# A change to a kernel

A Trainium2 kernel in raw Bass. Each change is traced through the code before it is run; then its result is given, and at the end why.

## The inputs

From the reference program:

~~~python
kernel_name = 'mk_gnn_preln_d2_gnn_r64_61bb0b'
~~~

The reference program's inputs, by name, type and shape:

~~~text
x: float32 [10000, 512]
src: int32 [15000]
dst: int32 [15000]
L0_gnn_W_l: float32 [3, 512, 512]
L0_gnn_W_r: float32 [3, 512, 512]
L0_gnn_b: float32 [3, 512]
L0_gnn_ln_g: float32 [3, 512]
L0_gnn_ln_b: float32 [3, 512]
L1_gnn_Ws_self: float32 [3, 512, 512]
L1_gnn_Ws_neigh: float32 [3, 512, 512]
L1_gnn_bs: float32 [3, 512]
~~~

## The kernel

This version passes the check below. Parts that the changes do not touch are left out, as marked.

~~~python
import concourse.bass as bass
from concourse import mybir
from contextlib import ExitStack
F32 = mybir.dt.float32
F32R = mybir.dt.float32r
BF16 = mybir.dt.bfloat16
I32 = mybir.dt.int32
ALU = mybir.AluOpType
ACT = mybir.ActivationFunctionType
AX = mybir.AxisListType
ds = bass.ds
P = 128
LN_EPS = 1e-5
def build_gnn(nc, x, src, dst, W_l, W_r, b0, ln_g, ln_b, Ws_self, Ws_neigh, b1, out):
# ... lines 15 to 19 left out
    QUAD = 4
# ... lines 21 to 32 left out
    NS = NT + QUAD
# ... lines 34 to 42 left out
    with ctx:
# ... lines 44 to 106 left out
        pos_read_i = sb("pos_read_i", [P, NS], I32)
# ... lines 108 to 160 left out
        gstage = sb("gstage", [P, QUAD], I32)
# ... lines 162 to 190 left out
        pos_ready = sem("pos_ready")
# ... lines 192 to 234 left out
        x_staged = sem("x_staged")
# ... lines 236 to 318 left out
        def is_last(q):
            return isinstance(q, int)
# ... lines 321 to 332 left out
        def rounds_of(eng, q):
            return (eng.value_load(rnd_i[0:1, 0, ds(q, 1)], min_val=0, max_val=K),
                    eng.value_load(rnd_i[0:1, 1, ds(q, 1)], min_val=0, max_val=K * NQ))
        def units_of(eng, t):
            return (eng.value_load(unit_i[0:1, 0, ds(t, 1)], min_val=0, max_val=CH // 2 - 1),
                    eng.value_load(unit_i[0:1, 1, ds(t, 1)], min_val=1, max_val=E // UNIT + 1))
# ... lines 339 to 341 left out
        def _(sp):
            def load_rows(b, row):
                sp.dma_start(row_in[b], x[ds(row, QUAD * P), :].rearrange("(p c) d -> p c d", c=QUAD)).then_inc(a_loaded[b], 16)
            def store_rows(s, b, row):
                wait_alone(sp, a_out, QUAD * (s + 1))
                sp.dma_start(H[0][ds(row, QUAD * P), :].rearrange("(p c) d -> p c d", c=QUAD), row_out[b]).then_inc(a_stored[b], 16)
# ... lines 348 to 383 left out
            def load_tile(l, q, j):
# ... lines 385 to 391 left out
                sp.dma_start(X[:, j, :, :], H[l][ds((QUAD * q + j) * P, P), :]
                             .rearrange("p (c k) -> p c k", c=KC)).then_inc(x_loaded[j], 16)
            def load_x1(q, j):
                wait_alone(sp, out_ready, ((L - 1) * NQ + q) * QUAD + j + 1)
                sp.dma_start(XR[:, j, :], x1_dram[ds((QUAD * q + j) * P, P), :]).then_inc(x1_loaded[j], 16)
            def store_tile(l, q, j):
                n = (l * NQ + q) * QUAD + j
                wait_alone(sp, out_ready, n + 1 + OUT_CREDIT)
                sp.dma_start(H[l + 1][ds((QUAD * q + j) * P, P), :], OUT[:, j, :]).then_inc(out_stored[j], 16)
            def store_x1(q, j):
                wait_alone(sp, x1_ready, QUAD * q + j + 1 + LAG)
                sp.dma_start(x1_dram[ds((QUAD * q + j) * P, P), :], Y[:, j, :]).then_inc(x1_stored[j], 16)
# ... lines 404 to 457 left out
        def _(pool):
# ... lines 459 to 471 left out
            nc.gpsimd.memset(pos_read_i[:, :], 0).then_inc(consts_made, 1)
# ... lines 473 to 479 left out
            for c in range(NT // 2):
                next_of(c)
            pool.wait_ge(quads_ready, 1)
            qh, nh = first_heavy(pool)
            qm, rounds_all = first_multi(pool)
            general = is_general(pool)
            rounds0 = pool.value_load(scal_i[0:1, 6:7], min_val=0, max_val=K - 1)
            plain_quads = pool.value_load(scal_i[0:1, 7:8], min_val=0, max_val=NQ - 1)
            for c in range(NT // 2, NT):
                next_of(c)
            pool.wait_ge(next_loaded, 16 * NT)
            pool.wait_ge(tab_built, 1)
            nexts = ntab[:, :, 8:8 + K]
            nc.gpsimd.tensor_scalar(nexts, nexts, float(-N), None, ALU.add).then_inc(next_link, 1)
            pool.wait_ge(next_link, 1)
            nc.gpsimd.tensor_tensor(nexts, nexts, nvalid[:, :, :], ALU.mult).then_inc(next_link, 1)
            pool.wait_ge(next_link, 2)
            nc.gpsimd.tensor_scalar(nexts, nexts, float(N), None, ALU.add).then_inc(next_link, 1)
            pool.wait_ge(next_link, 3)
            pool.dma_start(node_tab.rearrange("(p c) t -> p (c t)", p=P),
                           ntab[:, :, :].rearrange("p c t -> p (c t)")).then_inc(tab_stored, 16)
            pool.wait_ge(zero_rows, 16 * L)
            with pool.If(general > 0):
                pool.wait_ge(tab_stored, 16)
                pool.wait_ge(edges_loaded, 64)
                for b in range(2):
                    pool.wait_ge(a_stored[b], 16 * (NQ // 2))
                for k in range(4):
                    pool.dma_start(edge_tab.rearrange("(p c) t -> p (c t)", p=P)[:, k * CH:(k + 1) * CH],
                                   zeros[:, :]).then_inc(edge_zeroed, 16)
                with pool.Fori(0, EK // LG) as g:
                    nc.gpsimd.tensor_copy(stage_c[0:EP, :, 0], src_w[:, ds(LG * g, LG)]).then_inc(look_staged, 1)
                    nc.gpsimd.tensor_copy(stage_c[0:EP, :, 1], dst_w[:, ds(LG * g, LG)]).then_inc(look_staged, 1)
                    wait_alone(pool, look_staged, 2 * g + 2)
                    for c in range(LG):
                        for e in range(2):
                            pool.indirect_dma_start(
                                out=looked[:, c, e, :], out_offset=None, in_=node_tab,
                                in_offset=bass.IndirectOffsetOnAxis(ap=stage_c[:, c, e:e + 1], axis=0)).then_inc(look_loaded, 16)
                    wait_alone(pool, look_loaded, 32 * LG * (g + 1))
                    nc.gpsimd.tensor_copy(ctab[:, ds(LG * g, LG), :].rearrange("p a (e t) -> p a e t", e=2),
                                          looked[:, :, :, 0:2]).then_inc(look_done, 1)
                    wait_alone(pool, look_done, g + 1)
                pool.wait_ge(edge_placed, 1)
                pool.wait_ge(edge_zeroed, 64)
                with pool.Fori(0, EK // LG) as g:
                    nc.gpsimd.tensor_copy(stage_pi[:, :], put_i[:, ds(LG * g, LG)]).then_inc(put_staged, 1)
                    nc.gpsimd.tensor_copy(stage_pr[:, :, 0].bitcast(I32), put_r[:, ds(LG * g, LG), 0].bitcast(I32)).then_inc(put_staged, 1)
                    nc.gpsimd.tensor_copy(stage_pr[:, :, 3].bitcast(I32), put_r[:, ds(LG * g, LG), 3].bitcast(I32)).then_inc(put_staged, 1)
                    nc.gpsimd.tensor_copy(stage_pr[:, :, 1:3], put_r[:, ds(LG * g, LG), 1:3]).then_inc(put_staged, 1)
                    wait_alone(pool, put_staged, 4 * g + 4)
                    for c in range(LG):
                        pool.indirect_dma_start(
                            out=edge_tab, out_offset=bass.IndirectOffsetOnAxis(ap=stage_pi[:, c:c + 1], axis=0),
                            in_=stage_pr[:, c, :], in_offset=None, bounds_check=P * CH - 1,
                            oob_is_err=False).then_inc(put_stored, 16)
                    wait_alone(pool, put_stored, 16 * LG * (g + 1))
                pool.dma_start(edges_b[:, :, :].rearrange("p c t -> p (c t)"),
                               edge_tab.rearrange("(p c) t -> p (c t)", p=P)).then_inc(edges_back, 16)
                pool.wait_ge(edges_back, 16)
                pool.wait_ge(tables_ready, 1)
            def stage_table(h):
                pool.wait_ge(tab_stored, 16)
                nc.gpsimd.tensor_copy(tstage[:, :], pos_node_i[:, ds(within(QUAD * (qh + h), 0, NT), QUAD)]
                                      ).then_inc(row_staged, 1)
            def look_table(h, j):
                if j == 0:
                    wait_alone(pool, row_staged, h + 1)
                pool.indirect_dma_start(
                    out=nrow[:, j, :], out_offset=None, in_=node_tab,
                    in_offset=bass.IndirectOffsetOnAxis(ap=tstage[:, j:j + 1], axis=0)).then_inc(row_loaded, 16)
            def keep_table(h):
                four = ds(within(QUAD * (qh + h), 0, NT), QUAD)
                wait_alone(pool, row_loaded, 16 * QUAD * (h + 1))
                nc.gpsimd.tensor_copy(own_t[:, four], nrow[:, :, 2])
                nc.gpsimd.tensor_copy(inv_t[:, four], nrow[:, :, 1])
                nc.gpsimd.tensor_copy(nbr_i[:, :, four].rearrange("p r j -> p j r"), nrow[:, :, 8:8 + K]).then_inc(tabs_done, 1)
                wait_alone(pool, tabs_done, h + 1)
            def table(h):
                stage_table(h)
# ... lines 560 to 573 stand in the diff
                    in_offset=bass.IndirectOffsetOnAxis(ap=gstage[:, j:j + 1], axis=0)).then_inc(x0_loaded[j], 16)
            def neighbours(l):
                return (nbrp_i if l else nbr_i)[:, :, :].rearrange("p r t -> p (r t)")
            def look(q, h):
                nc.gpsimd.tensor_copy(tstage[:, :], nbr_i[:, 0, ds(QUAD * q, QUAD)]).then_inc(pl_staged, 1)
                wait_alone(pool, pl_staged, h + 1)
                for j in range(QUAD):
                    pool.indirect_dma_start(
                        out=nrow[:, j, :], out_offset=None, in_=node_tab,
                        in_offset=bass.IndirectOffsetOnAxis(ap=tstage[:, j:j + 1], axis=0)).then_inc(pl_loaded, 16)
                wait_alone(pool, pl_loaded, 16 * QUAD * (h + 1))
                nc.gpsimd.tensor_copy(nbrp_i[:, 0, ds(QUAD * q, QUAD)], nrow[:, :, 5].bitcast(I32)).then_inc(pl_done, 1)
                wait_alone(pool, pl_done, h + 1)
                with pool.If(q < qm):
                    rounds, past = (rounds0, 0) if isinstance(h, int) else rounds_of(pool, q)
                    with pool.Fori(0, rounds) as k:
                        e = past + k
                        cols = ds(within((k + 1) * NS + QUAD * q, NS, K * NS - QUAD), QUAD)
                        nc.gpsimd.tensor_copy(tstage[:, :], neighbours(0)[:, cols]).then_inc(pm_staged, 1)
                        wait_alone(pool, pm_staged, e + 1)
                        for j in range(QUAD):
                            pool.indirect_dma_start(
                                out=nrow[:, j, :], out_offset=None, in_=node_tab,
                                in_offset=bass.IndirectOffsetOnAxis(ap=tstage[:, j:j + 1], axis=0)).then_inc(pm_loaded, 16)
                        wait_alone(pool, pm_loaded, 16 * QUAD * (e + 1))
                        nc.gpsimd.tensor_copy(neighbours(1)[:, cols], nrow[:, :, 5].bitcast(I32)).then_inc(pm_done, 1)
                        wait_alone(pool, pm_done, e + 1)
            def stage_first(l, q, h):
                nc.gpsimd.tensor_copy(stage_i[:, :], neighbours(l)[:, ds(QUAD * q, QUAD)]).then_inc(g_staged, 1)
                wait_alone(pool, g_staged, l * nh + h + 1)
            def gather_first(l, q, h, j):
                wait_alone(pool, v_ready, QUAD * (l * nh + h) + j + 1)
                pool.indirect_dma_start(
                    out=G[:, j, :], out_offset=None, in_=H[l],
                    in_offset=bass.IndirectOffsetOnAxis(ap=stage_i[:, j:j + 1], axis=0)).then_inc(g_loaded[j], 16)
            def stage_add(l, q, j, k):
                t = within((k + 1) * NS + QUAD * q + j, NS, K * NS - 1)
                nc.gpsimd.tensor_copy(mstage[:, j:j + 1], neighbours(l)[:, ds(t, 1)]).then_inc(acc_staged[j], 1)
            def add_row(l, j, e):
                wait_alone(pool, acc_staged[j], e + 1)
                pool.indirect_dma_start(
                    out=G[:, j, :], out_offset=None, in_=H[l],
                    in_offset=bass.IndirectOffsetOnAxis(ap=mstage[:, j:j + 1], axis=0),
                    compute_op=ALU.add).then_inc(acc_loaded[j], 16)
            def second_neighbour(l, q, h, j, past):
                stage_add(l, q, j, 0)
                wait_alone(pool, g_loaded[j], 16 * (l * nh + h) + 16)
                add_row(l, j, l * rounds_all + past)
            def later_neighbour(l, q, j, past, k):
                e = l * rounds_all + past + k
                wait_alone(pool, acc_loaded[j], 16 * e)
                stage_add(l, q, j, k)
                add_row(l, j, e)
            def later_neighbours(l, q, slots, past, rounds):
                with pool.If(rounds > 1):
                    with pool.Fori(1, rounds) as k:
                        for j in slots:
                            later_neighbour(l, q, j, past, k)
            def sum_done(l, j, past, rounds):
                wait_alone(pool, acc_loaded[j], 16 * (l * rounds_all + past + rounds))
            def firsts(l):
                if l:
                    for j in range(QUAD):
                        wait_alone(pool, g_loaded[j], 16 * l * nh)
                stage_first(l, qh, 0)
            def begin_at_once(l):
                firsts(l)
                for j in range(QUAD):
                    gather_first(l, qh, 0, j)
                with pool.If(rounds0 > 0):
                    for j in range(QUAD):
                        second_neighbour(l, qh, 0, j, 0)
                    with pool.If(rounds0 > 1):
                        with pool.Fori(1, rounds0) as k:
                            for j in range(QUAD):
                                later_neighbour(l, qh, j, 0, k)
            def begun(l):
                with pool.If(rounds0 > 0):
                    for j in range(QUAD):
                        sum_done(l, j, 0, rounds0)
# ... lines 654 to 712 left out
            def gather_units(l, q, h, j):
                if j % 2:
                    return
                with pool.If(general > 0):
# ... lines 717 to 719 left out
                    with pool.Fori(0, units + units_too) as k:
# ... lines 721 to 723 left out
                        nc.gpsimd.tensor_copy(xstage_i[:, :], (edge_row if l else edge_id)[:, ds(2 * u, 2)]).then_inc(xg_staged, 1)
                        nc.gpsimd.tensor_copy(xstage_f[:, :].rearrange("p (a t) -> p a t", a=2),
                                              edge_dw[:, ds(2 * u, 2), :]).then_inc(xg_staged, 1)
# ... lines 727 to 735 left out
            def stage_again(q, j):
                nc.gpsimd.tensor_copy(astage[:, j:j + 1], pos_read_i[:, ds(QUAD * q + j, 1)]).then_inc(y_staged, 1)
# ... lines 738 to 749 left out
                        with pool.If(q > 0):
                            wait_alone(pool, y_loaded[j + 1], 16 * q)
                    stage_again(q, j + 1)
                else:
                    wait_alone(pool, y_loaded[0], 16 * q + 16)
                    stage_again(q + 1, 0)
            for j in range(QUAD):
                pool.sem_inc(x1_stored[j], 16)
            pool.sem_inc(fin_staged, QUAD)
            def stage_out(n, j):
                nc.gpsimd.tensor_copy(astage[:, QUAD + j:QUAD + j + 1], pos_node_i[:, ds(n, 1)]).then_inc(fin_staged, 1)
            def scatter_out(q, j, later):
                n = QUAD * q + j
                if not isinstance(q, int):
                    n = within(n, 0, NT - 1)
                wait_alone(pool, out_ready, (L - 1) * NT + n + 1 + OUT_CREDIT)
                wait_alone(pool, fin_staged, n + 1 + QUAD)
                pool.indirect_dma_start(
                    out=out, out_offset=bass.IndirectOffsetOnAxis(ap=astage[:, QUAD + j:QUAD + j + 1], axis=0),
                    in_=OUT[:, j, :], in_offset=None, bounds_check=N - 1, oob_is_err=False).then_inc(fin_stored[j], 16)
                if j == QUAD - 1:
                    wait_alone(pool, fin_stored[0], 16 * q + 16)
                elif later:
                    wait_alone(pool, fin_stored[j + 1], 16 * q)
                else:
                    with pool.If(q > 0):
                        wait_alone(pool, fin_stored[j + 1], 16 * q)
                stage_out(n + 1, (j + 1) % QUAD)
            def before(q, least):
                return pool.value_load(prev_i[0:1, ds(q, 1)], min_val=least, max_val=NQ - 2)
            def other_work(l, q, j):
                if l == LA - 1:
                    gather_x_again(q, j, False)
                if l == L - 1:
                    with pool.If(q > 0):
                        scatter_out(before(q, 0), j, False)
            def heavy_steps(l):
                if l == 0:
                    for j in range(2):
                        gather_x(qh, j)
                with pool.Fori(0, nh) as h:
                    q = within(qh + h, 0, NQ - 1)
                    after = within(qh + h + 1, 1, NQ)
                    rounds, past = rounds_of(pool, q)
                    rounds_too, past_too = rounds_of(pool, after)
                    with pool.If(h < nh - 1):
                        for j in range(QUAD):
                            wait_alone(pool, g_loaded[j], 16 * (l * nh + h) + 16)
                        stage_first(l, after, h + 1)
                        if l == 0:
                            stage_table(h + 2)
                    for j in range(QUAD):
                        if j < QUAD - 1:
                            with pool.If(rounds > 0):
                                sum_done(l, j + 1, past, rounds)
                            pool.sem_inc(acc_done, 1)
                        if l == 0 and j < 2:
                            gather_x(q, j + 2)
                        gather_units(l, q, h, j)
                        if j == 0:
                            with pool.If(rounds > 0):
                                second_neighbour(l, q, h, QUAD - 1, past)
                                later_neighbours(l, q, (2, 3), past, rounds)
                        with pool.If(h < nh - 1):
                            if l == 0 and j >= 2:
                                gather_x(after, j - 2)
                            gather_first(l, after, h + 1, j)
                            if l == 0:
                                look_table(h + 2, j)
                            if j:
                                with pool.If(rounds_too > 0):
                                    second_neighbour(l, after, h + 1, j - 1, past_too)
                                    if j == QUAD - 1:
                                        later_neighbours(l, after, (0, 1), past_too, rounds_too)
                                        sum_done(l, 0, past_too, rounds_too)
                            if j == QUAD - 1:
                                pool.sem_inc(acc_done, 1)
                                if l == 0:
                                    keep_table(h + 2)
                        other_work(l, q, j)
# ... lines 830 to 835 stand in the diff
                        look(qh, 0)
                    for j in range(QUAD):
                        pool.wait_ge(out_stored[j], 16 * (l * NQ + 1))
                if l == LA - 1:
                    stage_again(0, 0)
                if l == L - 1:
                    stage_out(0, 0)
                if l in (0, LA - 1, L - 1):
                    light_quads(l)
                else:
                    begin_at_once(l)
                    begun(l)
                    if l == 1:
                        with pool.Fori(1, nh) as h:
                            look(within(qh + h, 1, NQ - 1), h)
                if l == 0:
                    pool.wait_ge(tables_ready, 1)
                    units_all = all_units(pool)
                heavy_steps(l)
                if l == L - 1:
                    for j in range(QUAD):
                        scatter_out(NQ - 1, j, True)
            for j in range(QUAD):
                pool.wait_ge(fin_stored[j], 16 * NQ)
        @block.tensor
        def _(pe):
            mm = nc.tensor.matmul
            pe.wait_ge(consts_cast, 1)
            cnt = banks[2][:, 0:2 * NT]
            mm(cnt, zeros[0:EP, 0:P], zeros[0:EP, 0:2 * NT], start=True, stop=False, skip_group_check=True)
            with pe.Fori(0, EC // (2 * CB)) as i:
                for b in range(2):
                    pe.wait_ge(cnt_built, 2 * i + b + 1)
                    for c in range(CB):
                        last = mm(cnt, oh_a[:, b, c, :], oh_b[:, b, c, :, :].rearrange("p a k -> p (a k)"),
                                  start=False, stop=False, skip_group_check=True)
                    last.then_inc(cnt_used, 1)
            mm(cnt, zeros[0:EP, 0:P], zeros[0:EP, 0:2 * NT], start=False, stop=True, skip_group_check=True).then_inc(cnt_done, 1)
            pe.wait_ge(nodes_counted, 1)
            mm(banks[3][:, 0:4], below[:, :], nd[:, 0:4, NT - 1], start=True, stop=True)
            mm(banks[3][:, 4:8], ones[:, :], nd[:, 0:4, NT - 1], start=True, stop=True)
            mm(banks[3][:, 8:9], ones[:, :], nsm[:, 20:21], start=True, stop=True)
            mm(banks[3][:, 9:10], ones[0:EP, :], nsm[0:EP, 21:22], start=True, stop=True)
            mm(banks[3][0:1, 128:256], nsm[:, 22:23], ident[:, :], start=True, stop=True).then_inc(nodes_based, 1)
            def permute():
                perm = banks[1][:, 0:NT]
                mm(perm, zeros[:, 0:P], zeros[:, 0:NT], start=True, stop=False, skip_group_check=True)
                with pe.Fori(0, NQ // 2) as i:
                    for b in range(2):
                        pe.wait_ge(perm_built, 2 * i + b + 1)
                        for c in range(QUAD):
                            last = mm(perm, perm_oh[:, b, c, 0:P], perm_oh[:, b, c, P:], start=False, stop=False,
                                      skip_group_check=True)
                        last.then_inc(perm_used, 1)
                mm(perm, zeros[:, 0:P], zeros[:, 0:NT], start=False, stop=True, skip_group_check=True).then_inc(perm_done, 1)
            def turn_weights():
                pe.wait_ge(w_summed, 1)
                for k in range(8):
                    m, c = k // KC, k % KC
                    if k >= KC:
                        pe.wait_ge(w_copied, k + 1 - KC)
                    for nb in range(KC):
                        last = nc.tensor.transpose(banks[4 + c][:, nb * P:(nb + 1) * P],
                                                   wraw[:, 1 - m, nb, c * P:(c + 1) * P], ident[:, :])
                    last.then_inc(w_turned, 1)
            def turn_next_weights(l, first):
                for k in (first, first + 1):
                    if k == 0:
                        pe.wait_ge(wraw_loaded, 32 * KC * (l + 1))
                    elif k == KC:
                        pe.wait_ge(w_summed, l + 1)
                    if k > 1:
                        pe.wait_ge(w_copied, 8 * l + k - 1)
                    for nb in range(KC):
                        last = nc.tensor.transpose(banks[6 + k % 2][:, nb * P:(nb + 1) * P],
                                                   w_raw(l, k // KC)[:, nb, (k % KC) * P:(k % KC + 1) * P], ident[:, :])
                    last.then_inc(w_turned, 1)
            turn_weights()
            permute()
            pe.wait_ge(quads_ready, 1)
# ... lines 916 to 973 left out
            def heavy_tile(l, q, h, j):
                n = (l * NQ + q) * QUAD + j
                acc = psH[j % 2][:, :]
                weights_next = is_last(q) and l + 1 < LA
# ... lines 978 to 984 left out
                elif not is_last(q):
# ... lines 986 to 995 left out
                elif not is_last(q):
# ... lines 997 to 1004 left out
                            tile(l, q, j)
                pe.wait_ge(w_low, 8 * (l + 1))
                if l == 0:
                    pe.wait_ge(tables_ready, 1)
                    units_all = all_units(pe)
                sum_edges(l, qh, 0, 0)
                turn_v(l, 0, 0)
                for q, h in heavy_quads(pe, qh, others):
                    for j in range(QUAD):
                        heavy_tile(l, q, h, j)
        @block.scalar
        def _(act):
            def split_weights():
                for m in range(2):
                    for c in range(KC):
                        act.wait_ge(w_turned, KC * m + c + 1)
                        if m:
                            act.wait_ge(w_low, c + 1)
                        nc.scalar.activation(wcen[c], banks[4 + c][:, :], ACT.Copy,
                                             accum_out=wsum[:, c:c + 1]).then_inc(w_copied, 1)
                    for c in range(KC):
                        act.wait_ge(w_centred, KC * m + c + 1)
                        nc.scalar.copy(w_part(0, 2 * m)[:, c, :], wcen[c]).then_inc(w_high, 1)
            def copy_next_weights(l, first):
                for k in (first, first + 1):
                    act.wait_ge(w_turned, 8 * l + k + 1)
                    nc.scalar.activation(w_full(l, 1 - k // KC)[:, k % KC, :], banks[6 + k % 2][:, :], ACT.Copy,
                                         accum_out=wsum[:, k:k + 1]).then_inc(w_copied, 1)
            def high_next_weights(l, m, chunks):
                for c in chunks:
                    full = w_full(l, m)[:, c, :]
                    high = w_part(l, 2 * m)[:, c, :]
                    if l < LA:
                        k = KC * (1 - m) + c
                        act.wait_ge(w_mean, 2 + 3 * (l - 1) + (1 if m else 2 + c // 2))
                        nc.scalar.activation(high, full, ACT.Identity, bias=wneg[:, k:k + 1]).then_inc(w_high, 1)
                    else:
                        act.wait_ge(w_summed, l + 1)
                        nc.scalar.copy(high, full).then_inc(w_high, 1)
            act.wait_ge(edges_loaded, 64)
            for k in range(K):
                last = nc.scalar.copy(next_w[:, :, k], src_w[:, k:k + EC])
            last.then_inc(next_built, 1)
            def normalise(i, b, free):
                s = 2 * i + b
                act.wait_ge(a_stats, s + 1)
                nc.scalar.activation(ms[:, b, 0, :], mv[:, b, :, 1], ACT.Sqrt, bias=eps[:, 0:1]).then_inc(a_std, 1)
                act.wait_ge(a_norm, s + 1)
                if free:
                    act.wait_ge(a_stored[b], 16 * i)
                for j in range(QUAD):
                    nc.scalar.activation(row_out[b][:, j, :], row_in[b][:, j, :], ACT.Relu, bias=ms[:, b, 2, j:j + 1],
                                         scale=ms[:, b, 1, j:j + 1]).then_inc(a_out, 1)
            for b in range(2):
                normalise(0, b, False)
            with act.Fori(1, A_MID) as i:
                for b in range(2):
                    normalise(i, b, True)
            split_weights()
            with act.Fori(A_MID, NQ // 2) as i:
                for b in range(2):
                    normalise(i, b, True)
            act.wait_ge(quads_ready, 1)
            qh, nh = first_heavy(act)
            others = other_heavy(act)
            act.sem_inc(out_ready, OUT_CREDIT)
            act.sem_inc(xr_ready, XR_CREDIT)
            act.sem_inc(y_std, LAG)
            act.sem_inc(y_squared, LAG)
            for j in range(QUAD):
                act.sem_inc(out_stored[j], 16)
            def split(l, q, j):
                n = (l * NQ + q) * QUAD + j
                act.wait_ge(xt_ready, n + 1)
                act.wait_ge(h_ready, n + 1 + H_CREDIT - 2)
                nc.scalar.copy(xhi[:, j % 2, :, :].rearrange("p c k -> p (c k)"), psT[j % 2][:, :]).then_inc(xhi_ready, 1)
                if l < LA:
                    if l < LA - 1:
                        act.wait_ge(out_ready, n + 1)
                    else:
# ... lines 1085 to 1090 stand in the diff
                    wait_alone(act, tabs_done, h + 1)
                act.wait_ge(*x_in(l, q, j))
                wait_alone(act, v_ready, hn + 1 + V_CREDIT - T_CREDIT)
                nc.scalar.activation(T[:, j % 2, :], X[:, j, :, :].rearrange("p c k -> p (c k)"), ACT.Copy,
                                     scale=own_t[:, ds(QUAD * q + j, 1)]).then_inc(t_ready, 1)
            def normalise_x1(l, q, j):
                act.wait_ge(y_norm, QUAD * q + j + 1 + LAG)
                act.wait_ge(out_stored[j], 16 * ((LA - 1) * NQ + q) + 16)
                nc.scalar.activation(OUT[:, j, :], Y[:, j, :], ACT.Relu, bias=ystat[:, j, 5:6],
                                     scale=ystat[:, j, 4:5]).then_inc(out_ready, 1)
            def x1_root(l, q, j):
                act.wait_ge(y_mean, QUAD * q + j + 1 + LAG)
                nc.scalar.activation(SQ, Y[:, j, :], ACT.Square, bias=ystat[:, j, 1:2],
                                     accum_out=ystat[:, j, 2:3]).then_inc(y_squared, 1)
                act.wait_ge(y_squared, QUAD * q + j + 1 + LAG)
                nc.scalar.activation(ystat[:, j, 3:4], ystat[:, j, 2:3], ACT.Sqrt,
                                     bias=eps[:, 0:1], scale=1.0 / D).then_inc(y_std, 1)
            def back(l, q, j):
                n = (l * NQ + q) * QUAD + j
                act.wait_ge(hb_ready, n + 1 + HB_CREDIT)
                if l < LA:
                    nc.scalar.activation(SQ, HB[:, j % 2, :], ACT.Square,
                                         accum_out=stat[:, j % 2, 0:1]).then_inc(sq_ready, 1)
                    act.wait_ge(sq_ready, n + 1)
                    nc.scalar.activation(stat[:, j % 2, 1:2], stat[:, j % 2, 0:1], ACT.Sqrt,
                                         bias=eps[:, 0:1], scale=1.0 / D).then_inc(std_ready, 1)
                elif l < L - 1:
                    act.wait_ge(out_stored[j], 16 * (l * NQ + q) + 16)
                    nc.scalar.activation(OUT[:, j, :], HB[:, j % 2, :], ACT.Relu).then_inc(out_ready, 1)
            def split_next(l, q, j):
                if j < QUAD - 1:
                    split(l, q, j + 1)
                elif not is_last(q):
                    split(l, within(q + 1, 1, NQ - 1), 0)
                elif l < L - 1:
                    split(l + 1, 0, 0)
            def lagged(lag, l, q, j, do):
                if j >= lag:
                    do(l, q, j - lag)
                elif is_last(q):
                    do(l, q - 1, QUAD + j - lag)
                else:
                    with act.If(q > 0):
                        do(l, quad_before(q), QUAD + j - lag)
            def tile(l, q, j, h=None):
                weights_next = h is not None and is_last(q) and l < L - 1
                turned_next = weights_next and l + 1 < LA
                if h is None:
                    split_next(l, q, j)
                else:
                    act.wait_ge(v_turned, QUAD * (l * nh + h) + j + 1 + VT_CREDIT)
                    nc.scalar.copy(vhi[:, :, :].rearrange("p c k -> p (c k)"), psVT[:, :]).then_inc(vhi_ready, 1)
                    if turned_next and j == 0:
                        copy_next_weights(l + 1, 0)
                    if j < QUAD - 1:
                        own_part(l, q, h, j + 1)
                    elif not is_last(q):
                        own_part(l, within(q + 1, 1, NQ - 1), h + 1, 0)
                if l == LA - 1:
                    lagged(3, l, q, j, x1_root)
                if l < L - 1:
                    lagged(1, l, q, j, back)
                if weights_next and j > 1:
                    high_next_weights(l + 1, 0, (2 * j - 4, 2 * j - 3))
                if h is not None:
                    split_next(l, q, j)
                if l == LA - 1:
                    lagged(4, l, q, j, normalise_x1)
                if turned_next and j < QUAD - 1:
                    copy_next_weights(l + 1, 2 * j + 2)
# ... lines 1161 to 1166 stand in the diff
                        for j in range(QUAD):
                            tile(l, q, j)
                own_part(l, qh, 0, 0)
                for q, h in heavy_quads(act, qh, others):
                    for j in range(QUAD):
                        tile(l, q, j, h)
                if l < L - 1:
                    back(l, NQ - 1, QUAD - 1)
                if l == LA - 1:
                    for j in range(QUAD):
                        normalise_x1(l, NQ - 1, j)
                        if j < QUAD - 1:
                            x1_root(l, NQ - 1, j + 1)
        @block.vector
        def _(dve):
            v = nc.vector
            chain = [0]
            def link(ins):
                chain[0] += 1
                ins.then_inc(dve_chain, 1)
                dve.wait_ge(dve_chain, chain[0])
            def bc_in(ap, n):
                return ap.unsqueeze(2).broadcast_to([ap.shape[0], ap.shape[1], n])
            def bc_out(ap, n):
                return ap.unsqueeze(1).broadcast_to([ap.shape[0], n, ap.shape[1]])
            dve.wait_ge(consts_made, N_CONSTS)
            v.tensor_copy(nid[:, :], nid_i[:, :])
            v.tensor_copy(iota_b[:, :], iota_i[:, 0:P])
            v.tensor_copy(iota[:, :], iota_i[:, :])
            link(v.tensor_copy(diff[:, :], diff_i[:, :]))
            v.tensor_scalar(ident[:, :], diff[:, :], 0.0, None, ALU.is_equal)
            v.tensor_scalar(rank1[:, :], iota[:, 0:K], 1.0, None, ALU.add)
            v.tensor_scalar(real[:, :], nid[:, :], float(N), None, ALU.is_lt)
            v.tensor_scalar(below[:, :], diff[:, :], 0.0, None, ALU.is_gt).then_inc(consts_cast, 1)
            sf, df, af, bf, ns_e, self_e, e1, e2, snf, dnf = (e_f[:, k, :] for k in range(10))
            dve.wait_ge(edges_loaded, 64)
            v.tensor_copy(sf, src_w[:, 0:EC])
            link(v.tensor_copy(df, dst_w[:, 0:EC]))
            link(v.tensor_scalar(e1, df, 1.0 / NT, 0.5 / NT - 0.5, ALU.mult, ALU.add))
            link(v.tensor_copy(e_i[:, :], e1))
            v.tensor_tensor(self_b[:, :], sf, df, ALU.is_equal)
            link(v.tensor_copy(af, e_i[:, :]))
            v.tensor_tensor(self_e, sf, df, ALU.is_equal)
            link(v.scalar_tensor_tensor(bf, af, -float(NT), df, ALU.mult, ALU.add))
            link(v.tensor_scalar(e1, bf, float(NT), None, ALU.is_ge))
            link(v.scalar_tensor_tensor(e1, bf, 0.0, e1, ALU.is_lt, ALU.subtract))
            v.tensor_tensor(da_b[:, :], af, e1, ALU.subtract)
            link(v.scalar_tensor_tensor(db_b[:, :], e1, float(NT), bf, ALU.mult, ALU.add))
            def count_step(i, b):
                if not isinstance(i, int) or i > 1:
                    dve.wait_ge(cnt_used, i - 1)
                cols = ds(i * CB, CB)
                v.tensor_tensor(oh_b[:, b, :, 0, :], bc_out(iota_b[0:EP, 0:NT], CB), bc_in(db_b[:, cols], NT),
                                ALU.is_equal).then_inc(cnt_link, 1)
                v.tensor_tensor(oh_a[:, b, :, :], bc_out(iota_b[0:EP, :], CB), bc_in(da_b[:, cols], P), ALU.is_equal)
                dve.wait_ge(cnt_link, i + 1)
                v.tensor_tensor(oh_b[:, b, :, 1, :], oh_b[:, b, :, 0, :], bc_in(self_b[:, cols], NT),
                                ALU.mult).then_inc(cnt_built, 1)
            def moments(i, b):
                s = 2 * i + b
                if not isinstance(i, int) or i > 0:
                    dve.wait_ge(a_out, QUAD * (s - 1))
                dve.wait_ge(a_loaded[b], 16 * i + 16)
                for j in range(QUAD):
                    v.bn_stats(mvb[:, b, j, :], row_in[b][:, j, :]).then_inc(a_link, 1)
                wait_alone(dve, a_link, (QUAD + 1) * s + QUAD)
                for j in range(QUAD):
                    last = v.bn_aggr(mv[:, b, j, :], mvb[:, b, j, :])
                last.then_inc(a_stats, 1)
            def scales(i, b):
                s = 2 * i + b
                dve.wait_ge(a_std, s + 1)
                v.reciprocal(ms[:, b, 1, :], ms[:, b, 0, :]).then_inc(a_link, 1)
                dve.wait_ge(a_link, (QUAD + 1) * s + QUAD + 1)
                v.scalar_tensor_tensor(ms[:, b, 2, :], mv[:, b, :, 0], -1.0, ms[:, b, 1, :], ALU.mult,
                                       ALU.mult).then_inc(a_norm, 1)
            def counts(i):
                for b in range(2):
                    moments(i, b)
                    for k in range(STEPS * (2 * i + b), STEPS * (2 * i + b + 1)):
# ... lines 1247 to 1389 left out
            def perm_step(i, b):
                if not isinstance(i, int) or i > 1:
                    dve.wait_ge(perm_used, i - 1)
                cols = ds(i * QUAD, QUAD)
# ... lines 1394 to 1416 left out
            v.tensor_scalar(pos_read_i[:, 0:NT], pos_f[:, :], float(N - 1), None, ALU.min).then_inc(pos_ready, 1)
# ... lines 1418 to 1431 left out
            with dve.If(general > 0):
# ... lines 1433 to 1448 left out
                def in_buckets(k):
                    b = within(k + qh, 0, NQ - 1)
                    v.tensor_tensor(bk_eq[:, :, :], bc_in(iota[:, ds(QUAD * b, QUAD)], EK), bc_out(c_bk, QUAD),
                                    ALU.is_equal).then_inc(buck_link, 1)
                    return ds(QUAD * b, QUAD), ds(QUAD * b, 1)
# ... lines 1454 to 1481 left out
                def in_buckets_again(k):
                    b = within(k + qh, 0, NQ - 1)
                    v.tensor_tensor(bk_eq[:, :, :], bc_in(iota[:, ds(QUAD * b, QUAD)], EK), bc_out(c_bk, QUAD),
                                    ALU.is_equal).then_inc(buck2_link, 1)
                    return ds(QUAD * b, QUAD), ds(QUAD * b, 1)
# ... lines 1487 to 1572 left out
            def add_x1(l, q, j):
# ... lines 1574 to 1576 left out
                if is_last(q):
# ... lines 1578 to 1582 left out
            def split_next(l, q, j):
                if j < QUAD - 1:
                    split(l, q, j + 1)
                elif not is_last(q):
# ... lines 1587 to 1607 left out
            def complete(l, q, h, j):
                t = QUAD * q + j
                hn = QUAD * (l * nh + h) + j
                share = inv_t[:, ds(t, 1)]
# ... lines 1612 to 1622 left out
            def lagged(l, q, j, *steps):
# ... lines 1624 to 1630 left out
                for lag, do in steps:
                    if j < lag and is_last(q):
# ... lines 1633 to 1639 left out
            def complete_next(l, q, h, j):
                if j < QUAD - 1:
                    complete(l, q, h, j + 1)
                elif not is_last(q):
# ... lines 1644 to 1653 left out
            def tile(l, q, j, h=None):
                bias_first = [(1, add_bias)] if l < L - 1 else []
                weights_next = h is not None and is_last(q) and l < L - 1
# ... lines 1657 to 1744 left out
~~~

## The check

Each version is built for the chip and then run in the instruction-level simulator with its race detector on. The run must end, and the outputs must be finite and agree with the reference within bounds. A version can fail by a data race, a semaphore race, a deadlock, NaN or inf, wrong values, a read of memory that it has not written, or a refusal by the build. The simulator fills memory that was never written with NaN and refuses most reads of bytes that still belong to an earlier tile. The race detector takes semaphore waits and drains, with what follows from them, as order. Queue order serves between TensorE's matmuls and transposes, except in the row-tile case below; on another engine it does not order a compute instruction's write after an earlier compute instruction's read, whatever the distance. It also counts as data races, when nothing orders them, two engines on one PSUM bank and 32-partition quadrant, reads included; two matmuls from different row tiles of one tiling mode into one bank and quadrant; and two Pool instructions in which different Q7 cores both read or both write the same 16 partitions, the cores being counted from each operand's start partition. A wait on an engine's compute instruction covers its earlier compute instructions. Most reads of SBUF or PSUM bytes last written under another tensor's name are refused, padding included.

## Change 1, to the kernel above

~~~diff
--- before.py
+++ after.py
@@ -560,14 +560,11 @@
                 for j in range(QUAD):
                     look_table(h, j)
                 keep_table(h)
-            def stage_x(q, j):
-                nc.gpsimd.tensor_copy(gstage[:, j:j + 1], pos_read_i[:, ds(QUAD * q + j, 1)]).then_inc(x_staged, 1)
             def gather_x(q, j):
                 n = QUAD * q + j
                 if j == 0:
                     wait_alone(pool, h_ready, n + 1)
                 wait_alone(pool, xr_ready, n + 1)
-                stage_x(q, j)
                 wait_alone(pool, x_staged, n + 1)
                 pool.indirect_dma_start(
                     out=X[:, j, :, :].rearrange("p c k -> p (c k)"), out_offset=None, in_=H[0],
@@ -830,6 +827,8 @@
             for b in range(2):
                 pool.wait_ge(a_stored[b], 16 * (NQ // 2))
             pool.wait_ge(pos_ready, 1)
+            for j in range(QUAD):
+                nc.gpsimd.tensor_copy(gstage[:, j:j + 1], pos_read_i[:, j:j + 1]).then_inc(x_staged, 1)
             for l in range(L):
                 if l:
                     if l == 1:
@@ -1085,6 +1084,8 @@
                         act.wait_ge(out_ready, l * NT + j + 1)
                         act.wait_ge(x1_ready, QUAD * q + j + 1)
                     nc.scalar.copy(XR[:, j, :], X[:, j, :, :].rearrange("p c k -> p (c k)")).then_inc(xr_ready, 1)
+                    if l == 0 and not is_last(q):
+                        nc.scalar.copy(gstage[:, j:j + 1], pos_read_i[:, ds(QUAD * q + QUAD + j, 1)]).then_inc(x_staged, 1)
             def own_part(l, q, h, j):
                 hn = QUAD * (l * nh + h) + j
                 if l == 0 and j == 0:
@@ -1161,6 +1162,7 @@
                 if weights_next and j == QUAD - 1:
                     high_next_weights(l + 1, 1, range(KC))
             split(0, 0, 0)
+            nc.scalar.copy(gstage[:, 0:1], pos_read_i[:, QUAD:QUAD + 1]).then_inc(x_staged, 1)
             for l in range(L):
                 with act.If(qh > 0):
                     with act.Fori(0, qh) as q:
~~~

### Trace

1. Diff, in order.
   - Pool: `stage_x` goes, with its call in `gather_x`. Touches `gstage` column j and `x_staged`.
   - Pool, after `pos_ready`: four copies `gstage[:, j:j+1]` <- `pos_read_i[:, j:j+1]`, each +1 on `x_staged`.
   - ScalarE, in `split` after the `XR` copy: for l == 0 and a register q, `gstage[:, j]` <- `pos_read_i` column 4q+4+j, +1 on `x_staged`.
   - ScalarE, after `split(0, 0, 0)`: `gstage[:, 0]` <- column 4, +1.

2. Counting starts with Pool's copies, which give 1..4 for n = 0..3. `is_last(q)` is `isinstance(q, int)`, so `split(0, 0, 0)` stages nothing; the explicit copy of column 4 supplies n = 4, count 5. Tile (q=0, j=0) then calls `split(l, q, 1)` with register q: column 0+4+1 = 5, count 6. Then come columns 6 and 7. Tile j=3 calls `split(l, q+1, 0)`: column 4+4 = 8, count 9. No number is skipped or doubled.

3. A middle trip, q = 5, j = 2: `split(l, q, 3)` stages column 27 and makes the count 28. `gather_x(6, 3)` has n = 27 and waits for 28 on slot 3. Value, slot and count agree.

4. At the end, the tile of quad NQ-2, j=3, calls `split` with register q = NQ-1, j=0. It reads column 4(NQ-1)+4 = NT. `pos_read_i` has NS = NT + 4 columns, and the Pool memset covers all of them. The final integer q stages no more. One surplus increment remains, 4NQ+1 in all; gathers stop at n = NT-1. Even a bound of q = NQ-1 with j=3 gives NT+3 = NS-1, inside the tensor.

5. With qh = 0 the light loop is skipped. Does that lose a staging? The explicit copy stands outside `act.If(qh > 0)`, and `heavy_quads` drives the same `tile` code, so counts stay. `split(l + 1, 0, 0)` has l = 1, where the new condition is false.

6. Overwrite of offsets: can ScalarE rewrite `gstage[:, j]` while gather n still reads it? `split` starts with `act.wait_ge(xt_ready, n + 1)`, the transposed X tile, which needs gather n's data. Its completion means that the offsets were consumed. The rewrite is ordered after it.

7. Who wrote `pos_read_i` before ScalarE reads it? Pool waits `pos_ready` before issuing the first gather; that gather leads through the transpose to `xt_ready`. DVE's write of 0:NT and the earlier memset both precede it through this chain.

8. Could the new dependence hang? `gather_x` n already waits for `xr_ready` n+1, raised by ScalarE's `XR` copies after `XR_CREDIT`. If that credit is one quad, the copy releasing n is the one in `split` of n-4, and the new staging follows it at once with no new wait. The constant's line is left out, but a four-slot X implies four.

9. Operands: ScalarE reads and writes SBUF in int32. The Trainium skill's ScalarE page gives fp32 compute inside; `cnt` of 2*NT columns fits one bank, so NT <= 256 and N <= 32768, exact in fp32. The kernel already sends the edge index table `src_w` through `nc.scalar.copy`.

10. `x_staged` now has two incrementing engines. Could the fifth increment stand in for Pool's second, third or fourth? `gather_x(0, 0)` waits only for 1. ScalarE's first increment follows gather 0, whereas Pool's wait for 2 belongs to gather 1. With nothing else in between, the count 2 could come from Pool copy 0 plus ScalarE's copy.
   What lies between the four copies and the first gather decides it. With l = 0, `light_quads(0)` runs first, and its lines are left out. For heavy work, `table(h)` must run before `stage_first`, and `keep_table` waits `tabs_done`, an increment of a Pool copy issued after the four. Such a wait covers all four. If the tables precede gather 0, the race closes; if light gathers come first, it stays open. The printed lines do not settle this order.

11. From n = 4 on, ScalarE is the only incrementer, in order, and Pool has passed its waits for 1..4. If Pool's four copies are known complete by then, no substitution is possible there.

12. Weighing: counts, columns, overwrite order and liveness close. The riskiest new access is the first ScalarE increment of `x_staged` beside Pool's waits for 2..4, closed by a `tabs_done` wait if the tables come first. No printed line shows a gather ahead of them, so a pass is the likelier forecast, with a semaphore race as the main alternative.

Verdict before the run: it passes the check (chance of passing: 62 in 100).

### Result

The version failed with a semaphore race.

~~~text
SemaphoreRace: Activation (I-16417) increments semaphore 166:x_staged from 4 to 5 and is not ordered after Pool (I-2022)'s wait for it >= 2, which can be met by Pool (I-1994) (incremented it to 2) and also by this update: on hardware the wait may pass after either.
~~~

## Trying a fix

Step 10 found this race: ScalarE's `x_staged` increment from 4 to 5 can replace Pool's second increment in its wait for 2. Nothing orders the increment after all four copies. A Pool wait for 4 before the first gather supplies that for waits 2 to 4.

~~~diff
--- before.py
+++ after.py
@@ -830,4 +830,5 @@
             for j in range(QUAD):
                 nc.gpsimd.tensor_copy(gstage[:, j:j + 1], pos_read_i[:, j:j + 1]).then_inc(x_staged, 1)
+            pool.wait_ge(x_staged, QUAD)
             for l in range(L):
                 if l:
~~~

Gather 0 is now issued after all four Pool increments, and ScalarE's first increment follows that gather's data through `xt_ready`. It is therefore ordered after every increment that the waits for 1 to 4 count. Pool's own copies meet the new wait, so it cannot hang. The remaining risk is a second fault in left-out lines, such as the slot credits or the last surplus staging; it looks small. Chance of passing: 85 in 100.

The patched version passed the check.

The run confirms that the reported race is gone and that no other fault shows; the patched version was not run on a chip. The lines that lead from gather 0's data to `xt_ready` are left out, so that link rests on the pass and not on printed code. The wait cures the fault and keeps ScalarE's staging. It gives up one overlap: Pool issues nothing of layer 0, gather 0 included, until all four copies are done. The printed lines show no second place to mend.

## Why change 1 failed

The rule for a wait for at least a count decides the case: an increment that the wait did not count but that could meet it must be ordered after the wait or after the increments that it counted. Before the change Pool alone incremented `x_staged` in the printed lines, and each increment came from a copy that `gather_x` issued just before its own wait.

On hardware the wait may pass after either update. At the wait for 2, a stale `gstage` column would need Pool's second copy to be unfinished after gather 0 and the transpose, which was not run, so harm on a chip is unclear.

The trace in hindsight. Step 10 reached the right semaphore, engines and wait, but left the answer to whether a `tabs_done` wait comes before the first gather, in left-out lines. The run shows that nothing there closed the race.

Step 11 holds for Pool's gathers from n = 4 on if Pool's four copies are known complete, but is false if its "has passed its waits for 1..4" is taken of the moment at which ScalarE makes its increment for n = 4. The ScalarE copy after `split(0, 0, 0)` is held by tile 0 only, so the waits for 2, 3 and 4 may be outstanding. In the patched version they may still be outstanding, but the increments they count are done.

Step 12 treated the open race as the lesser chance. The counts of steps 2 to 4 agree with the printed code.

To carry over. When staging moves partly to another engine but keeps one semaphore, check for each increment of the second engine that, for every wait of the consumer that does not count it but that it could meet, it is ordered after the wait or after the increments which that wait counted. Checking only that the totals match leaves this race.
